# A change to a kernel

A Trainium2 kernel in raw Bass for eight cores. Each change is traced through the code before it is run; then its result is given, and at the end why.

## The inputs

From the reference program:

~~~python
kernel_name = 'mk_recurrent_d1_jaxref_1024_8783a4'
~~~

The reference program's inputs, by name, type and shape, before any split over the cores:

~~~text
L0_attn_x: float32 [8, 4096, 1024]
L0_attn_decay_logit: float32 [1024]
L0_attn_W: float32 [1024, 1024]
L0_attn_b: float32 [1024]
L0_attn_conv_w: float32 [1024, 1, 5]
L0_attn_conv_b: float32 [1024]
L0_ffn_cn_w1: float32 [1024, 1024]
L0_ffn_cn_b1: float32 [1024]
L0_ffn_cn_w2: float32 [1024, 512]
L0_ffn_cn_b2: float32 [512]
L0_ffn_cn_w3: float32 [512, 256]
L0_ffn_cn_b3: float32 [256]
L0_ffn_cn_w4: float32 [256, 1]
L0_ffn_cn_b4: float32 [1]
L0_ffn_gc_w1: float32 [1024, 512]
L0_ffn_gc_b1: float32 [512]
L0_ffn_gc_w2: float32 [512, 256]
L0_ffn_gc_b2: float32 [256]
L0_ffn_gc_w3: float32 [256, 1]
L0_ffn_gc_b3: float32 [1]
L0_ffn_adaptive_range: float32 [1]
~~~

## The kernel

This version passes the check below. Parts that the changes do not touch are left out, as marked.

~~~python
import numpy as np
from contextlib import ExitStack
import concourse.bass as bass
import concourse.mybir as mybir
from concourse.bass_utils import run_bass_kernel_spmd
F32 = mybir.dt.float32
BF16 = mybir.dt.bfloat16
AF = mybir.ActivationFunctionType
ALU = mybir.AluOpType
AX = mybir.AxisListType
P = 128
D = 1024
NCH = D // P
T = 4096
TT = 256
NT = T // TT
NB = T // P
EPS = 1e-5
N_CORES = 8
GROUPS = [(0,), (1,), (2, 3), (4, 5), (6, 7), (8, 9), (10, 11), (12, 13), (14,), (15,)]
def group_of(i):
    return [i in g for g in GROUPS].index(True)
SV_DL = 0
SV_BATT = 8
SV_CONVB = 16
SV_B1 = 24
SV_B2 = 32
SV_B3 = 36
SV_GB1 = 38
SV_GB2 = 42
SV_CW = 44
SV_W4 = 84
SV_G3 = 86
SV = 88
def build_nc():
    nc = bass.Bass("TRN2", target_bir_lowering=False)
    xt = nc.dram_tensor("x_t", [NT, P, NCH * TT], F32, kind="ExternalInput").ap()
    xr_h = nc.dram_tensor("x_n", [NT, P, 2 * D], F32, kind="ExternalInput").ap()
    wts_h = nc.dram_tensor("w_ret_t", [4, P, 2 * D], F32, kind="ExternalInput").ap()
    w1_h = nc.dram_tensor("cn_w1", [P, NCH, D], F32, kind="ExternalInput").ap()
    w2_h = nc.dram_tensor("cn_w2", [P, NCH, 512], F32, kind="ExternalInput").ap()
    w3_h = nc.dram_tensor("cn_w3", [P, 4, 256], F32, kind="ExternalInput").ap()
    g1_h = nc.dram_tensor("gc_w1", [P, NCH, 512], F32, kind="ExternalInput").ap()
    g2_h = nc.dram_tensor("gc_w2", [P, 4, 256], F32, kind="ExternalInput").ap()
    sv_h = nc.dram_tensor("svec", [P, SV], F32, kind="ExternalInput").ap()
    sr_h = nc.dram_tensor("srow", [1, 4], F32, kind="ExternalInput").ap()
    yt = nc.dram_tensor("y_t", [NT, P, NCH * TT], F32, kind="ExternalOutput").ap()
    scr = nc.dram_tensor("scr_stats", [NB * 2 * P], F32, kind="Internal").ap()
    uses = [0] * 8
    slot = {}
    held = [None] * 8
    def place(key, bank):
        slot[key] = (bank, uses[bank], held[bank])
        uses[bank] += 1
        held[bank] = key
# ... lines 56 to 101 left out
    with ExitStack() as ctx:
        e_ = ctx.enter_context
        def sb(name, shape, dt):
            return e_(nc.sbuf_tensor(name, shape, dt))
        def sem(name):
            return e_(nc.semaphore(name))
        wtsb = sb("wtsb", [P, NCH, D], BF16)
        w1b = sb("w1b", [P, NCH, D], BF16)
        wy = sb("wy", [P, 4, D], BF16)
        w2b = sb("w2b", [P, NCH, 512], BF16)
        w3b = sb("w3b", [P, 4, 256], BF16)
        w4b = sb("w4b", [P, 2, P], BF16)
        gw2b = sb("gw2b", [P, 4, 256], BF16)
        gw3b = sb("gw3b", [P, 2, P], BF16)
        diag = sb("diag", [P, 40, P], BF16)
        svec = sb("svec_s", [P, SV], F32)
        srb = sb("srb", [P, 4], F32)
        a_t = sb("a_t", [P, NCH], F32)
        a_s = sb("a_s", [P, NCH], F32)
        oma = sb("oma", [P, NCH], F32)
        bsum = sb("bsum", [P, NCH], F32)
# ... lines 123 to 126 left out
        carry = sb("carry", [P, NCH], F32)
        ones_f = sb("ones_f", [P, P], F32)
        sel = sb("sel", [P, 4], F32)
        gcvb = sb("gcvb", [P, NCH], BF16)
        gch1b = sb("gch1b", [P, 4], BF16)
        gch2b = sb("gch2b", [P, 2], BF16)
        bnst = sb("bnst", [P, 4, 2, 6], F32)
        sd = sb("sd", [P, NB], F32)
        stat = sb("stat", [P, NT, 2, 2], F32)
        mrT = [sb(f"mrT{i}", [P, 32], F32) for i in range(2)]
        rm = sb("rm", [P, NB], F32)
        rmsum = sb("rmsum", [P, 1], F32)
        MR = sb("MR", [P, 512], F32)
        xn = [sb(f"xn{i}", [P, NCH * TT], F32) for i in range(3)]
        xnb = [sb(f"xnb{i}", [P, NCH, TT + 4], BF16) for i in range(2)]
        scanb = sb("scanb", [P, NCH, TT], F32)
        svb = sb("svb", [P, NCH, TT], BF16)
        Us = sb("Us", [P, NCH, TT], F32)
        Vs = sb("Vs", [P, NCH, TT], F32)
        h1 = [sb(f"h1_{i}", [P, NCH, TT], BF16) for i in range(2)]
        h2 = [sb(f"h2_{i}", [P, 4, TT], BF16) for i in range(2)]
        h3 = [sb(f"h3_{i}", [P, 2, TT], BF16) for i in range(2)]
        pre = sb("pre", [P, 4, 2, TT], F32)
        tk = [sb(f"tk{i}", [P, TT], F32) for i in range(3)]
        kt = [sb(f"kt{i}", [P, TT], F32) for i in range(2)]
        al2 = sb("al2", [P, TT], F32)
        be2 = sb("be2", [P, TT], F32)
        al3, be3 = kt
        sv_ = [sb(f"sret{i}", [P, NCH * TT], F32) for i in range(2)]
        Zb = sb("Zb", [P, NCH * TT], F32)
        xsum = sb("xsum", [P, 4, TT], BF16)
        xr = [sb(f"xr{i}", [P, NCH * TT], F32) for i in range(2)]
        pb = [e_(nc.psum_tensor(f"pb{i}", [P, 512], F32)) for i in range(8)]
        gw1b = sv_[1][:].bitcast(BF16).rearrange("p (c m) -> p c m", c=NCH)
        vs_flat = Vs[:].rearrange("p c t -> p (c t)")
        ring = [xr[0], xr[1], Zb, vs_flat, xn[2]]
        z_sb = scanb[:, 0, :]
        spread = scanb[:].rearrange("p c t -> p (c t)")
        ident = Us[:, 0, 0:P]
        def ct(t):
            return t[:].rearrange("p (c t) -> p c t", c=NCH)
        def bl(t):
            return t[:, :].rearrange("p (b f) -> p b f", b=2)
        def by_tile(t):
            return t[:].rearrange("p (t b) -> p t b", b=2)
        s_small = sem("s_small")
        s_w1 = sem("s_w1")
        s_w2 = sem("s_w2")
        s_w3 = sem("s_w3")
        s_g1 = sem("s_g1")
        s_g2 = sem("s_g2")
# ... lines 178 to 187 left out
        s_full = [sem(f"s_full{i}") for i in range(8)]
        s_at = sem("s_at")
        s_set = sem("s_set")
        s_diag = sem("s_diag")
# ... lines 192 to 194 left out
        s_id = sem("s_id")
# ... lines 196 to 203 left out
        s_gd = sem("s_gd")
        s_ga = sem("s_ga")
        s_ln1 = sem("s_ln1")
        s_xn = sem("s_xn")
        s_cast = sem("s_cast")
        s_halo = sem("s_halo")
        s_scan = sem("s_scan")
        s_car = sem("s_car")
        s_sv = sem("s_sv")
        s_xs = sem("s_xs")
        s_sh = sem("s_sh")
        s_snap = sem("s_snap")
        s_ku = sem("s_ku")
# ... lines 217 to 224 left out
        s_ev = sem("s_ev")
# ... lines 226 to 230 left out
        block = e_(nc.Block())
        def emptied(key):
            if key == "gz":
                return s_gd, 2
# ... lines 235 to 251 left out
        def _(sync):
            sync.dma_start(out=svec[:], in_=sv_h).then_inc(s_small, 16)
            sync.dma_start(out=srb[:], in_=sr_h.broadcast_to([P, 4])).then_inc(s_small, 16)
            def ring_load(i):
                if i >= 5:
                    sync.wait_ge(s_z, i - 4)
                sync.dma_start(out=ring[i % 5][:, :], in_=xr_h[i]).then_inc(s_rl[i % 5], 16)
            def x_load(k):
                sync.dma_start(out=xn[k % 3][:], in_=xt[k]).then_inc(s_x[k % 3], 16)
            def w_load(i):
                if i >= 2:
                    sync.wait_ge(s_wc, i - 1)
                sync.dma_start(out=sv_[i % 2][:], in_=wts_h[i]).then_inc(s_wst[i % 2], 16)
            def mr_load(k):
                if k >= 3:
                    sync.wait_ge(s_xn, k)
                sync.wait_ge(s_scr, 128)
                sync.dma_start(
                    out=MR[:], in_=scr[k * 512:(k + 1) * 512].partition_broadcast(P)).then_inc(s_mr, 16)
            def mean_spread(k):
                sync.wait_ge(s_mr, 16 * (k - 1))
                sync.dma_start(out=ct(xn[k % 3]), in_=MR[:, 0:TT].unsqueeze(1).broadcast_to([P, NCH, TT])
                               ).then_inc(s_nm[k % 3], 16)
            ring_load(0)
            x_load(0)
            ring_load(1)
            ring_load(2)
            x_load(1)
            ring_load(3)
            ring_load(4)
# ... lines 282 to 285 left out
            w_load(2)
            ring_load(10)
            ring_load(11)
            w_load(3)
            for i in range(12, NT):
                ring_load(i)
            for h in range(2):
                sync.wait_ge(s_mrT, h + 1)
                dst = scr[h * 4096:(h + 1) * 4096].rearrange("(j i q) -> i j q", i=4, q=32)
                for i in range(4):
                    sync.dma_start(out=dst[i], in_=mrT[h][32 * i:32 * i + 32, :]).then_inc(s_scr, 16)
            mr_load(2)
            for k in range(NT):
                if k + 2 < NT:
                    if k == 0:
                        sync.wait_ge(s_z, 15)
                    else:
                        sync.wait_ge(s_out3, k)
                    mean_spread(k + 2)
                if k + 3 < NT:
                    mr_load(k + 3)
                if k == NT - 1:
                    sync.wait_ge(s_out3, NT - 2)
                    sync.dma_start(out=xn[(NT - 3) % 3][:], in_=xt[NT - 1]).then_inc(s_xl, 16)
                if k >= 1:
                    sync.wait_ge(s_xa[(k - 1) % 2], 16 * ((k - 1) // 2 + 1))
                    sync.dma_start(out=yt[k - 1], in_=xr[(k - 1) % 2][:]).then_inc(s_out[(k - 1) % 2], 16)
            for h in range(2):
                sync.wait_ge(s_fin, NT + h)
                sync.dma_start(
                    out=yt[NT - 1].rearrange("p (g h f) -> p g h f", g=2, h=2)[:, :, h, :],
                    in_=xr[(NT - 1) % 2][:].rearrange("p (g h f) -> p g h f", g=2, h=2)[:, :, h, :]
                ).then_inc(s_out[(NT - 1) % 2], 16)
            sync.wait_ge(s_out[0], 16 * (NT // 2))
            sync.wait_ge(s_out[1], 16 * (NT // 2 + 1))
        @block.gpsimd
        def _(pool):
            pool.dma_start(out=w1b[:], in_=w1_h).then_inc(s_w1, 16)
            pool.memset(ident, 1.0).then_inc(s_id, 1)
            pool.wait_ge(s_id, 1)
            pool.affine_select(out=ident, in_=ident, pattern=[[1, P]], compare_op=ALU.is_equal, fill=0.0,
                               base=0, channel_multiplier=-1).then_inc(s_id, 1)
            pool.wait_ge(s_small, 32)
            for i in range(40):
                d = pool.affine_select(
                    out=diag[:, i, :],
                    in_=svec[:, SV_CW + i:SV_CW + i + 1].broadcast_to([P, P]),
                    pattern=[[1, P]], compare_op=ALU.is_equal, fill=0.0,
                    base=0, channel_multiplier=-1)
            d.then_inc(s_diag, 1)
            def halo(k):
                if k + 1 < NT:
                    pool.wait_ge(s_xn, k + 2)
                    pool.tensor_copy(out=xnb[k % 2][:, :, TT + 2:TT + 4], in_=ct(xn[(k + 1) % 3])[:, :, 0:2])
                    if k >= 1:
                        pool.wait_ge(s_ev, 4 * k)
                    pool.tensor_copy(out=xnb[(k + 1) % 2][:, :, 0:2],
                                     in_=ct(xn[k % 3])[:, :, TT - 2:TT]).then_inc(s_halo, 1)
                else:
                    pool.wait_ge(s_ev, 4 * (k - 1))
                    pool.memset(xnb[k % 2][:, :, TT + 2:TT + 4], 0.0).then_inc(s_halo, 1)
            def add_x(k):
                pool.wait_ge(s_nm[k % 3], 16 * ((k - 2) // 3 + 1))
                pool.dma_start(out=xn[k % 3][:], in_=xt[k], accum_op=ALU.add).then_inc(s_xc[k % 3], 16)
            def add_residual(k):
                pool.wait_ge(s_fin, k + 1)
                pool.dma_start(out=xr[k % 2][:], in_=xt[k], accum_op=ALU.add).then_inc(s_xa[k % 2], 16)
            pool.memset(xnb[0][:, :, 0:2], 0.0)
            pool.wait_ge(s_r, 2)
            pool.dma_start(out=w2b[:], in_=w2_h).then_inc(s_w2, 16)
            pool.dma_start(out=w3b[:], in_=w3_h).then_inc(s_w3, 16)
            halo(0)
            pool.wait_ge(s_r, 4)
            pool.dma_start(out=gw2b[:], in_=g2_h).then_inc(s_g2, 16)
            pool.wait_ge(s_wc, 4)
            pool.dma_start(out=gw1b, in_=g1_h).then_inc(s_g1, 16)
            for k in range(NT):
                if k + 2 < NT:
                    add_x(k + 2)
                if k + 1 < NT:
                    halo(k + 1)
                if k >= 1:
                    add_residual(k - 1)
        @block.scalar
        def _(act):
            act.wait_ge(s_small, 32)
            act.activation(out=a_t[:], in_=svec[:, SV_DL:SV_DL + 8], func=AF.Tanh, scale=0.5).then_inc(s_at, 1)
            def filled(key):
                b, before, _ = slot[key]
                act.wait_ge(s_full[b], before + 1)
                return pb[b]
            def root(g):
                a, b = 2 * GROUPS[g][0], 2 * GROUPS[g][-1] + 2
                act.wait_ge(s_ve, g + 1)
                act.activation(out=sd[:, a:b], in_=sd[:, a:b], func=AF.Sqrt).then_inc(s_sq, 1)
            def cast_x(k):
                act.wait_ge(s_xn, k + 1)
                act.activation(out=xnb[k % 2][:, :, 2:TT + 2], in_=ct(xn[k % 3]), func=AF.Copy).then_inc(s_cast, 1)
            def cast_scan(k):
                act.wait_ge(s_scan, k + 1)
                act.activation(out=svb[:], in_=scanb[:], func=AF.Copy).then_inc(s_sv, 1)
            def gelu_u(k, j):
                bank = filled(("u", k, j))
                for m in (0, 1):
                    act.activation(out=h1[1][:, 2 * j + m, :], in_=bank[:, m * TT:(m + 1) * TT], func=AF.Gelu,
                                   bias=svec[:, SV_B1 + 2 * j + m:SV_B1 + 2 * j + m + 1]).then_inc(s_h1[0], 1)
            def snap(k, j):
                act.wait_ge(s_sh, 4 * k + j + 1)
                if k >= 1:
                    act.wait_ge(s_vr, 4 * (k - 1) + j + 1)
                act.activation(out=pb[slot[("v", k, j)][0]][:], in_=pb[slot[("u", k, j)][0]][:],
                               func=AF.Copy).then_inc(s_snap, 1)
            def keep_u(k, j):
                bank = filled(("u", k, j))
                if k >= 1:
                    act.wait_ge(s_pm, 8 * (k - 1) + 4 + j + 1)
                act.activation(out=Us[:, 2 * j:2 * j + 2, :], in_=bank[:].rearrange("p (c t) -> p c t", c=2),
                               func=AF.Copy).then_inc(s_ku, 1)
            def gelu_pre(k, c, j):
                n = 8 * k + 4 * (c - 1) + j
                act.wait_ge(s_pre, n + 1)
                for m in (0, 1):
                    act.activation(out=h1[0][:, 2 * j + m, :], in_=pre[:, n % 4, m, :], func=AF.Gelu,
                                   bias=svec[:, SV_B1 + 2 * j + m:SV_B1 + 2 * j + m + 1]).then_inc(s_h1[c], 1)
            def gelu2(k, c, d):
                bank = filled(("l2", k, c, d))
                for m in (0, 1):
                    e = 2 * d + m
                    act.activation(out=h2[c == 0][:, e, :], in_=bank[:, m * TT:(m + 1) * TT], func=AF.Gelu,
                                   bias=svec[:, SV_B2 + e:SV_B2 + e + 1]).then_inc(s_h2[c], 1)
            def gelu3(k, c):
                bank = filled(("l3", k, c))
                for m in (0, 1):
                    act.activation(out=h3[c == 0][:, m, :], in_=bank[:, m * TT:(m + 1) * TT], func=AF.Gelu,
                                   bias=svec[:, SV_B3 + m:SV_B3 + m + 1]).then_inc(s_h3[c], 1)
            def tanh_k(k, c):
                bank = filled(("l4", k, c))
                act.activation(out=tk[c][:], in_=bank[:, 0:TT], func=AF.Tanh, scale=0.5,
                               bias=half_b[:, 0:1]).then_inc(s_tk[c], 1)
            def evict(k, d):
                bank = filled(("a", k, d))
                if d == 0 and k >= 2:
                    act.wait_ge(s_fin, k - 1)
                for m in (0, 1):
                    e = 2 * d + m
                    a = act.activation(out=ct(sv_[k % 2])[:, e, :], in_=bank[:, m * TT:(m + 1) * TT],
                                       func=AF.Identity, bias=bsum[:, e:e + 1])
                a.then_inc(s_ev, 1)
            def tanh_out(k):
                act.wait_ge(s_out3, k + 1)
                act.activation(out=Zb[:], in_=Zb[:], func=AF.Silu).then_inc(s_tg, 1)
# ... lines 437 to 481 left out
            for k in range(NT):
# ... lines 483 to 497 left out
                if k + 1 < NT:
                    for j in range(4):
                        snap(k + 1, j)
                    gelu_pre(k, 2, 0)
                    gelu_u(k + 1, 0)
                    keep_u(k + 1, 0)
                    gelu_pre(k, 2, 1)
                    for j in range(1, 4):
                        gelu_u(k + 1, j)
                    keep_u(k + 1, 1)
                    gelu_pre(k, 2, 2)
                    gelu_pre(k, 2, 3)
                    gelu2(k + 1, 0, 0)
                    keep_u(k + 1, 2)
                    keep_u(k + 1, 3)
                    gelu2(k + 1, 0, 1)
                    cast_scan(k + 1)
                    gelu3(k + 1, 0)
                    gelu2(k, 2, 0)
                    tanh_k(k + 1, 0)
                else:
                    for j in range(4):
                        gelu_pre(k, 2, j)
                    gelu2(k, 2, 0)
                gelu2(k, 2, 1)
# ... lines 523 to 529 left out
        def _(dve):
# ... lines 531 to 544 left out
            def settle(inst):
                inst.then_inc(s_kd, 1)
                n_kd[0] += 1
                dve.wait_ge(s_kd, n_kd[0])
            def stats(g):
                for i in GROUPS[g]:
                    dve.wait_ge(s_rl[i % 5], 16 * (i // 5 + 1))
                    for b in range(2):
                        for h in range(2):
                            n = dve.bn_stats(out=bnst[:, 2 * (i % 2) + b, h, :],
                                             in_=bl(ring[i % 5])[:, b, h * 512:(h + 1) * 512])
                n.then_inc(s_bn, 1)
                dve.wait_ge(s_bn, g + 1)
                for i in GROUPS[g]:
                    for b in range(2):
                        n = dve.bn_aggr(out=stat[:, i, :, b], in_=bnst[:, 2 * (i % 2) + b, :, :])
                n.then_inc(s_ag, 1)
                dve.wait_ge(s_ag, g + 1)
                a, b = GROUPS[g][0], GROUPS[g][-1] + 1
                dve.tensor_scalar(out=by_tile(sd)[:, a:b, :], in0=stat[:, a:b, 1, :], scalar1=float(EPS),
                                  scalar2=None, op0=ALU.add).then_inc(s_ve, 1)
            def inverse(g):
                a, b = GROUPS[g][0], GROUPS[g][-1] + 1
                dve.wait_ge(s_sq, g + 1)
                dve.reciprocal(out=stat[:, a:b, 1, :], in_=by_tile(sd)[:, a:b, :]).then_inc(s_r, 1)
            def turn(h):
                dve.wait_ge(s_r, group_of(8 * h + 7) + 1)
                settle(dve.tensor_scalar(out=stat[:, 8 * h:8 * h + 8, 0, :], in0=stat[:, 8 * h:8 * h + 8, 0, :],
                                         scalar1=-1.0, scalar2=None, op0=ALU.mult))
                dve.transpose(out=mrT[h][:],
                              in_=stat[:, 8 * h:8 * h + 8, :, :].rearrange("p t s b -> p (t s b)")).then_inc(s_mrT, 1)
            def spread_out(k):
                dve.wait_ge(s_id, 2)
                if k == 0:
                    dve.tensor_copy(out=sel[:], in_=ident[:, 0:P:32])
                dve.wait_ge(s_r, group_of(k) + 1)
                for b in range(2):
                    for s in range(2):
                        n = 4 * k + 2 * b + s
                        i = dve.tensor_scalar(out=spread[:, n * P:(n + 1) * P], in0=ident,
                                              scalar1=stat[:, k, s, b:b + 1], scalar2=None, op0=ALU.mult)
                i.then_inc(s_spread, 1)
            def normalise(k):
                if k < 2:
                    x4 = xn[k % 3][:].rearrange("p (c b q) -> p c b q", c=NCH, b=2)
                    bank, before, _ = slot[("mr", k)]
                    dve.wait_ge(s_full[bank], before + 1)
                    mr4 = pb[bank][:].rearrange("p (b s q) -> p b s q", b=2, s=2)
                    dve.wait_ge(s_x[k % 3], 16)
                    dve.tensor_sub(out=x4, in0=x4,
                                   in1=mr4[:, :, 0, :].unsqueeze(1).broadcast_to([P, NCH, 2, P])).then_inc(s_ln1, 1)
                    dve.wait_ge(s_ln1, k + 1)
                    dve.tensor_mul(out=x4, in0=x4,
                                   in1=mr4[:, :, 1, :].unsqueeze(1).broadcast_to([P, NCH, 2, P])).then_inc(s_xn, 1)
                else:
                    dve.wait_ge(s_xc[k % 3], 16 * ((k - 2) // 3 + 1))
                    dve.tensor_mul(out=ct(xn[k % 3]), in0=ct(xn[k % 3]),
                                   in1=MR[:, TT:2 * TT].unsqueeze(1).broadcast_to([P, NCH, TT])).then_inc(s_xn, 1)
            def pair_sum(k):
                dve.wait_ge(s_cast, k + 1)
                if k >= 1:
                    dve.wait_ge(s_sh, 4 * k)
                x = xnb[k % 2]
                dve.tensor_add(out=xsum[:], in0=x[:, 0:4, 2:TT + 2], in1=x[:, 4:8, 2:TT + 2]).then_inc(s_xs, 1)
            def scan(k):
                dve.wait_ge(s_xn, max(k + 1, 2))
                if k >= 1:
                    dve.wait_ge(s_sv, k)
                    dve.wait_ge(s_car, k)
                for c in range(NCH):
                    s = dve.tensor_tensor_scan(
                        out=scanb[:, c, :], data0=a_s[:, c:c + 1].broadcast_to([P, TT]),
                        data1=ct(xn[k % 3])[:, c, :], initial=carry[:, c:c + 1], op0=ALU.mult, op1=ALU.add)
                s.then_inc(s_scan, 1)
                dve.wait_ge(s_scan, k + 1)
                dve.tensor_copy(out=carry[:], in_=scanb[:, :, TT - 1]).then_inc(s_car, 1)
            def scale_w(i):
                dve.wait_ge(s_wst[i % 2], 16 * (i // 2 + 1))
                for b in range(2):
                    c = 2 * i + b
                    w = dve.tensor_scalar(out=wtsb[:, c, :], in0=bl(sv_[i % 2])[:, b, :],
                                          scalar1=oma[:, c:c + 1], scalar2=None, op0=ALU.mult)
                w.then_inc(s_wc, 1)
            def halves(bank):
                return bank[:].rearrange("p (c t) -> p c t", c=2)
            def pair(t):
                return t[:].unsqueeze(1).broadcast_to([P, 2, TT])
            def whole(t):
                return t[:].unsqueeze(1).broadcast_to([P, NCH, TT])
            def coupling(c):
                return dve.tensor_scalar(out=tk[c][:], in0=tk[c][:], scalar1=c1col[:], scalar2=c0col[:],
                                         op0=ALU.mult, op1=ALU.add)
            def cycle1(k):
                dve.wait_ge(s_tk[0], k + 1)
                settle(coupling(0))
                def mul(j):
                    b, before, _ = slot[("v", k, j)]
                    dve.wait_ge(s_full[b], before + 1)
                    if k >= 1:
                        dve.wait_ge(s_h1[2], 8 * (k - 1) + 2 * j + 2)
                    dve.tensor_mul(out=pre[:, j, :, :], in0=pair(tk[0]), in1=halves(pb[b])).then_inc(s_pm, 1)
                def add(j, n):
                    dve.wait_ge(s_pm, 8 * k + j + n)
                    dve.wait_ge(s_ku, 4 * k + j + n)
                    p = pre[:, j:j + n, :, :].rearrange("p a b t -> p (a b) t")
                    dve.tensor_add(out=p, in0=p, in1=Us[:, 2 * j:2 * (j + n), :]).then_inc(s_pre, n)
# ... lines 651 to 657 left out
            def cycle2(k):
# ... lines 659 to 664 left out
                def v_mul(j):
                    if k >= 1:
                        dve.wait_ge(s_pre, 8 * k)
                    dve.tensor_mul(out=Vs[:, 2 * j:2 * j + 2, :], in0=pair(be2),
                                   in1=halves(pb[slot[("v", k, j)][0]])).then_inc(s_vr, 1)
                def u_mul(j, n):
                    dve.wait_ge(s_h1[1], 8 * k + 2 * (j + n))
                    dve.tensor_mul(out=pre[:, j:j + n, :, :].rearrange("p a b t -> p (a b) t"),
                                   in0=al2[:].unsqueeze(1).broadcast_to([P, 2 * n, TT]),
                                   in1=Us[:, 2 * j:2 * (j + n), :]).then_inc(s_pm, n)
                def add(j, n):
                    dve.wait_ge(s_vr, 4 * k + j + n)
                    dve.wait_ge(s_pm, 8 * k + 4 + j + n)
                    p = pre[:, j:j + n, :, :].rearrange("p a b t -> p (a b) t")
                    dve.tensor_add(out=p, in0=p, in1=Vs[:, 2 * j:2 * (j + n), :]).then_inc(s_pre, n)
# ... lines 680 to 689 left out
            def coefficients(k):
                dve.wait_ge(s_tk[2], k + 1)
                settle(coupling(2))
                dve.tensor_mul(out=kt[0][:], in0=tk[2][:], in1=be2[:])
                settle(dve.tensor_mul(out=kt[1][:], in0=tk[2][:], in1=al2[:]))
                dve.tensor_sub(out=al3[:], in0=al2[:], in1=kt[0][:])
                settle(dve.tensor_add(out=be3[:], in0=be2[:], in1=kt[1][:]))
            def rotate(k):
                x = xn[k % 3]
                dve.tensor_mul(out=ct(Zb), in0=whole(al3), in1=ct(x))
                dve.wait_ge(s_halo, k + 1)
                dve.wait_ge(s_cast, k + 1)
                dve.tensor_mul(out=ct(x), in0=whole(be3), in1=ct(x)).then_inc(s_zm, 1)
                dve.wait_ge(s_zm, k + 1)
                dve.tensor_add(out=ct(Zb)[:, 0:2, :], in0=ct(Zb)[:, 0:2, :], in1=ct(x)[:, 4:6, :])
                dve.tensor_sub(out=ct(Zb)[:, 2:4, :], in0=ct(Zb)[:, 2:4, :], in1=ct(x)[:, 6:8, :])
                dve.tensor_sub(out=ct(Zb)[:, 4:6, :], in0=ct(Zb)[:, 4:6, :], in1=ct(x)[:, 0:2, :])
                dve.tensor_add(out=ct(Zb)[:, 6:8, :], in0=ct(Zb)[:, 6:8, :],
                               in1=ct(x)[:, 2:4, :]).then_inc(s_out3, 1)
            def rotate_half(k, h):
                x = xn[k % 3]
                u, w = slice(2 * h, 2 * h + 2), slice(4 + 2 * h, 6 + 2 * h)
                both = [ct(b).rearrange("p (g h d) t -> p g h d t", g=2, h=2)[:, :, h, :, :] for b in (Zb, x)]
                def four(b):
                    return b[:].unsqueeze(1).unsqueeze(1).broadcast_to([P, 2, 2, TT])
                dve.tensor_mul(out=both[0], in0=four(al3), in1=both[1])
                dve.wait_ge(s_halo, k + 1)
                dve.wait_ge(s_cast, k + 1)
                dve.tensor_mul(out=both[1], in0=four(be3), in1=both[1]).then_inc(s_zm, 1)
                dve.wait_ge(s_zm, k + 1 + h)
                first, second = (ALU.add, ALU.subtract) if h == 0 else (ALU.subtract, ALU.add)
                dve.tensor_tensor(out=ct(Zb)[:, u, :], in0=ct(Zb)[:, u, :], in1=ct(x)[:, w, :], op=first)
                dve.tensor_tensor(out=ct(Zb)[:, w, :], in0=ct(Zb)[:, w, :], in1=ct(x)[:, u, :],
                                  op=second).then_inc(s_out3, 1)
            def finish_half(k, h):
                dve.wait_ge(s_tg, k + 1 + h)
                dve.wait_ge(s_ev, 4 * k + 4)
                g, s, x, o = [ct(b).rearrange("p (g h d) t -> p g h d t", g=2, h=2)[:, :, h, :, :]
                              for b in (Zb, sv_[k % 2], xn[(k - 2) % 3], xr[k % 2])]
                dve.tensor_mul(out=g, in0=g, in1=s).then_inc(s_f2, 1)
                dve.wait_ge(s_f2, h + 1)
                dve.wait_ge(s_xl, 16)
                dve.wait_ge(s_out[k % 2], 16 * (k // 2))
                dve.tensor_add(out=o, in0=g, in1=x).then_inc(s_fin, 1)
            def finish(k):
                dve.wait_ge(s_tg, k + 1)
                dve.wait_ge(s_ev, 4 * k + 4)
                if k >= 2:
                    dve.wait_ge(s_out[k % 2], 16 * (k // 2))
                dve.tensor_mul(out=xr[k % 2][:], in0=Zb[:], in1=sv_[k % 2][:]).then_inc(s_fin, 1)
# ... lines 740 to 750 left out
            dve.tensor_sub(out=w1b[:, 4:6, :], in0=w1b[:, 4:6, :], in1=w1b[:, 0:2, :])
            dve.tensor_sub(out=w1b[:, 2:4, :], in0=w1b[:, 2:4, :], in1=w1b[:, 6:8, :]).then_inc(s_wx, 1)
            pair_sum(0)
            stats(2)
            inverse(2)
            normalise(1)
            scan(0)
            stats(3)
            inverse(3)
            scale_w(0)
            scale_w(1)
            stats(4)
            inverse(4)
# ... lines 764 to 770 left out
            for g in range(7, 10):
                stats(g)
                inverse(g)
            turn(1)
            dve.wait_ge(s_r, len(GROUPS))
            settle(dve.tensor_mul(out=by_tile(rm), in0=stat[:, :, 0, :], in1=stat[:, :, 1, :]))
            dve.reduce_sum(out=rmsum[:], in_=rm[:], axis=AX.X)
            dve.wait_ge(s_sv, 1)
            dve.wait_ge(s_car, 1)
            dve.wait_ge(s_z, NT)
            dve.tensor_copy(out=z_sb, in_=pb[6][:, 0:256]).then_inc(s_gd, 1)
            dve.wait_ge(s_full[4], slot["gz"][1] + 1)
            dve.tensor_scalar(out=gcvb[:], in0=pb[4][:, 0:8], scalar1=pb[4][:, 8:9], scalar2=float(1.0 / T),
                              op0=ALU.add, op1=ALU.mult).then_inc(s_gd, 1)
# ... lines 785 to 788 left out
            for k in range(NT):
# ... lines 790 to 794 left out
                    pair_sum(k + 1)
                cycle2(k)
                if k + 1 < NT:
                    scan(k + 1)
                if k + 2 < NT:
                    normalise(k + 2)
                if k >= 1:
                    finish(k - 1)
            coefficients(NT - 1)
            rotate_half(NT - 1, 0)
            rotate_half(NT - 1, 1)
            finish_half(NT - 1, 0)
            finish_half(NT - 1, 1)
        @block.tensor
        def _(pe):
            def empty(key):
                b, _, before = slot[key]
                if before is not None:
                    pe.wait_ge(*emptied(before))
                return pb[b], s_full[b]
            def z_sum(i):
                pe.wait_ge(s_r, group_of(i) + 1)
                for b in range(2):
                    for q in range(4):
                        n = 2 * i + b
                        m = pe.matmul(out=pb[6][32 * q:32 * q + 32, 0:256],
                                      lhsT=stat[:, i, 1, b:b + 1].broadcast_to([P, 32]),
                                      rhs=bl(ring[i % 5])[:, b, q * 256:(q + 1) * 256],
                                      start=(n == 0), stop=(n == NB - 1))
                m.then_inc(s_z, 1)
            def spread_rows(k):
                bank, full = empty(("mr", k))
                pe.wait_ge(s_spread, k + 1)
                for n in range(4):
                    i = pe.matmul(out=bank[:, n * P:(n + 1) * P], lhsT=ones_f[:],
                                  rhs=spread[:, (4 * k + n) * P:(4 * k + n + 1) * P], start=True, stop=True)
                i.then_inc(full, 1)
            def product(bank, j, parts, first=True, whole_bank=False):
                for m in (0, 1):
                    e = slice((2 * j + m) * P, (2 * j + m + 1) * P)
                    for n, (w, x) in enumerate(parts):
                        i = pe.matmul(out=bank[:, m * TT:(m + 1) * TT], lhsT=w[:, e], rhs=x,
                                      start=(first and n == 0 and not (whole_bank and m == 1)),
                                      stop=(n == len(parts) - 1), skip_group_check=whole_bank)
                return i
            def y_net(k, j):
                b = slot[("v", k, j)][0]
                pe.wait_ge(s_snap, 4 * k + j + 1)
                x = xnb[k % 2]
                product(pb[b], j, [(wy[:, n, :], x[:, c, 2:TT + 2]) for n, c in enumerate((0, 1, 6, 7))],
                        first=False, whole_bank=True).then_inc(s_full[b], 1)
            def s_net(k, j):
                bank, _ = empty(("u", k, j))
                if j == 0:
                    pe.wait_ge(s_xs, k + 1)
                product(bank, j, [(w1b[:, c, :], xsum[:, n, :]) for n, c in enumerate((0, 1, 6, 7))],
                        whole_bank=True).then_inc(s_sh, 1)
            def u_net(k, j):
                bank, full = pb[slot[("u", k, j)][0]], s_full[slot[("u", k, j)][0]]
                pe.wait_ge(s_snap, 4 * k + j + 1)
                product(bank, j, [(w1b[:, c, :], xnb[k % 2][:, c, 2:TT + 2]) for c in range(2, 6)],
                        first=False, whole_bank=True).then_inc(full, 1)
            def layer2_half(k, c, d):
                bank, full = empty(("l2", k, c, d))
                for m in (0, 1):
                    e = 2 * d + m
                    for cc in range(NCH):
                        if e == 0 and cc % 2 == 0:
                            pe.wait_ge(s_h1[c], 8 * k + cc + 2)
                        i = pe.matmul(out=bank[:, m * TT:(m + 1) * TT], lhsT=w2b[:, cc, e * P:(e + 1) * P],
                                      rhs=h1[c == 0][:, cc, :], start=(cc == 0), stop=(cc == NCH - 1))
                i.then_inc(full, 1)
            def layer2(k, c):
                layer2_half(k, c, 0)
                layer2_half(k, c, 1)
            def layer3(k, c):
                bank, full = empty(("l3", k, c))
                for m in (0, 1):
                    for cc in range(4):
                        if m == 0 and cc % 2 == 0:
                            pe.wait_ge(s_h2[c], 4 * k + cc + 2)
                        i = pe.matmul(out=bank[:, m * TT:(m + 1) * TT], lhsT=w3b[:, cc, m * P:(m + 1) * P],
                                      rhs=h2[c == 0][:, cc, :], start=(cc == 0), stop=(cc == 3))
                i.then_inc(full, 1)
            def layer4(k, c):
                bank, full = empty(("l4", k, c))
                for cc in range(2):
                    pe.wait_ge(s_h3[c], 2 * k + cc + 1)
                    i = pe.matmul(out=bank[:, 0:TT], lhsT=w4b[:, cc, :], rhs=h3[c == 0][:, cc, :],
                                  start=(cc == 0), stop=(cc == 1))
                i.then_inc(full, 1)
            def attention(k, e):
                key = ("a", k, e // 2)
                bank, full = empty(key) if e % 2 == 0 else (pb[slot[key][0]], s_full[slot[key][0]])
                if e == 0:
                    pe.wait_ge(s_sv, k + 1)
                o = bank[:, (e % 2) * TT:(e % 2 + 1) * TT]
                for c in range(NCH):
                    pe.matmul(out=o, lhsT=wtsb[:, c, e * P:(e + 1) * P], rhs=svb[:, c, :],
                              start=(c == 0), stop=False)
                if e == 0:
                    pe.wait_ge(s_halo, k + 1)
                for t in range(5):
                    i = pe.matmul(out=o, lhsT=diag[:, e * 5 + t, :], rhs=xnb[k % 2][:, e, t:t + TT],
                                  start=False, stop=(t == 4))
                if e % 2 == 1:
                    i.then_inc(full, 1)
            def written(b):
                pe.matmul(out=pb[b][:], lhsT=ones_f[:], rhs=ones_f[:].unsqueeze(1).broadcast_to([P, 4, P]),
                          start=True, stop=True)
            pe.wait_ge(s_set, 1)
            for b in (1, 3, 5):
# ... lines 907 to 913 left out
            pe.wait_ge(s_wy, 1)
            pe.wait_ge(s_cast, 1)
            for j in range(3):
                s_net(0, j)
# ... lines 918 to 922 left out
            z_sum(3)
            pe.wait_ge(s_xn, 2)
            written(7)
            s_net(0, 3)
# ... lines 927 to 938 left out
            pe.wait_ge(s_wc, 4)
            pe.wait_ge(s_diag, 1)
            for e in range(4):
                attention(0, e)
# ... lines 943 to 950 left out
            for h in range(2):
                pe.matmul(out=bank[:, h:NCH:2], lhsT=z_sb[:, h * P:(h + 1) * P], rhs=sel[:], start=True, stop=True)
            pe.matmul(out=bank[:, 8:9], lhsT=ones_f[:], rhs=rmsum[:], start=True, stop=True).then_inc(full, 1)
            bank, full = empty("g1")
            pe.wait_ge(s_gd, 2)
# ... lines 956 to 977 left out
            for k in range(NT):
# ... lines 979 to 994 left out
                if k + 1 < NT:
                    pe.wait_ge(s_cast, k + 2)
                    for j in range(4):
                        s_net(k + 1, j)
# ... lines 999 to 1015 left out
def kernel(**inputs):
    x = np.asarray(inputs["L0_attn_x"], dtype=np.float32)
    W = np.asarray(inputs["L0_attn_W"], dtype=np.float32)
    svec = np.zeros((P, SV), dtype=np.float32)
    def col_layout(v, nch):
        return np.ascontiguousarray(np.asarray(v, dtype=np.float32).reshape(nch, P).T)
    svec[:, SV_DL:SV_DL + 8] = col_layout(inputs["L0_attn_decay_logit"], 8)
    svec[:, SV_BATT:SV_BATT + 8] = col_layout(inputs["L0_attn_b"], 8)
    svec[:, SV_CONVB:SV_CONVB + 8] = col_layout(inputs["L0_attn_conv_b"], 8)
    svec[:, SV_B1:SV_B1 + 8] = col_layout(inputs["L0_ffn_cn_b1"], 8)
    svec[:, SV_B2:SV_B2 + 4] = col_layout(inputs["L0_ffn_cn_b2"], 4)
    svec[:, SV_B3:SV_B3 + 2] = col_layout(inputs["L0_ffn_cn_b3"], 2)
    svec[:, SV_GB1:SV_GB1 + 4] = col_layout(inputs["L0_ffn_gc_b1"], 4)
    svec[:, SV_GB2:SV_GB2 + 2] = col_layout(inputs["L0_ffn_gc_b2"], 2)
    cw = np.asarray(inputs["L0_attn_conv_w"], np.float32).reshape(D, 5)
    svec[:, SV_CW:SV_CW + 40] = cw.reshape(NCH, P, 5).transpose(1, 0, 2).reshape(P, 40)
    svec[:, SV_W4:SV_W4 + 2] = col_layout(inputs["L0_ffn_cn_w4"], 2)
    svec[:, SV_G3:SV_G3 + 2] = col_layout(inputs["L0_ffn_gc_w3"], 2)
    srow = np.zeros((1, 4), dtype=np.float32)
    srow[0, 0] = np.asarray(inputs["L0_ffn_cn_b4"], np.float32).reshape(())
    srow[0, 1] = np.asarray(inputs["L0_ffn_gc_b3"], np.float32).reshape(())
    srow[0, 2] = np.asarray(inputs["L0_ffn_adaptive_range"], np.float32).reshape(())
    def w_layout(w, nch):
        w = np.asarray(w, np.float32)
        return np.ascontiguousarray(w.reshape(nch, P, w.shape[1]).transpose(1, 0, 2))
    common = {
        "w_ret_t": np.ascontiguousarray(
            W.T.reshape(4, 2, P, D).transpose(0, 2, 1, 3).reshape(4, P, 2 * D)),
        "cn_w1": w_layout(inputs["L0_ffn_cn_w1"], NCH),
        "cn_w2": w_layout(inputs["L0_ffn_cn_w2"], NCH),
# ... lines 1046 to 1068 left out
~~~

## The check

Each version is built for the chip and then run in the instruction-level simulator with its race detector on. The run must end, and the outputs must be finite and agree with the reference within bounds. A version can fail by a data race, a semaphore race, a deadlock, NaN or inf, wrong values, a read of memory that it has not written, or a refusal by the build. The simulator fills memory that was never written with NaN and refuses most reads of bytes that still belong to an earlier tile.

## Change 1, to the kernel above

~~~diff
--- before.py
+++ after.py
@@ -31,7 +31,8 @@
 SV_CW = 44
 SV_W4 = 84
 SV_G3 = 86
-SV = 88
+SV_C4 = 88
+SV = 120
 def build_nc():
     nc = bass.Bass("TRN2", target_bir_lowering=False)
     xt = nc.dram_tensor("x_t", [NT, P, NCH * TT], F32, kind="ExternalInput").ap()
@@ -111,9 +112,10 @@
         w2b = sb("w2b", [P, NCH, 512], BF16)
         w3b = sb("w3b", [P, 4, 256], BF16)
         w4b = sb("w4b", [P, 2, P], BF16)
-        gw2b = sb("gw2b", [P, 4, 256], BF16)
-        gw3b = sb("gw3b", [P, 2, P], BF16)
-        diag = sb("diag", [P, 40, P], BF16)
+        diag = sb("diag", [P, 16, P], BF16)
+        taps = sb("taps", [P, 32, 32], BF16)
+        fold = sb("fold", [P, 32], F32)
+        xq = sb("xq", [P, 4, NCH, TT], BF16)
         svec = sb("svec_s", [P, SV], F32)
         srb = sb("srb", [P, 4], F32)
         a_t = sb("a_t", [P, NCH], F32)
@@ -130,11 +132,8 @@
         gcvb = sb("gcvb", [P, NCH], BF16)
         gch1b = sb("gch1b", [P, 4], BF16)
         gch2b = sb("gch2b", [P, 2], BF16)
-        bnst = sb("bnst", [P, 4, 2, 6], F32)
-        sd = sb("sd", [P, NB], F32)
         stat = sb("stat", [P, NT, 2, 2], F32)
         mrT = [sb(f"mrT{i}", [P, 32], F32) for i in range(2)]
-        rm = sb("rm", [P, NB], F32)
         rmsum = sb("rmsum", [P, 1], F32)
         MR = sb("MR", [P, 512], F32)
         xn = [sb(f"xn{i}", [P, NCH * TT], F32) for i in range(3)]
@@ -160,6 +159,11 @@
         gw1b = sv_[1][:].bitcast(BF16).rearrange("p (c m) -> p c m", c=NCH)
         vs_flat = Vs[:].rearrange("p c t -> p (c t)")
         ring = [xr[0], xr[1], Zb, vs_flat, xn[2]]
+        gw2b = xsum
+        gw3b = h3[0][:, :, 0:P]
+        bnst = kt[0][:, 0:48].rearrange("p (a b c) -> p a b c", a=4, b=2)
+        sd = kt[1][:, 0:NB]
+        rm = kt[1][:, NB:2 * NB]
         z_sb = scanb[:, 0, :]
         spread = scanb[:].rearrange("p c t -> p (c t)")
         ident = Us[:, 0, 0:P]
@@ -168,7 +172,7 @@
         def bl(t):
             return t[:, :].rearrange("p (b f) -> p b f", b=2)
         def by_tile(t):
-            return t[:].rearrange("p (t b) -> p t b", b=2)
+            return t[:, :].rearrange("p (t b) -> p t b", b=2)
         s_small = sem("s_small")
         s_w1 = sem("s_w1")
         s_w2 = sem("s_w2")
@@ -207,6 +211,10 @@
         s_xn = sem("s_xn")
         s_cast = sem("s_cast")
         s_halo = sem("s_halo")
+        s_right = sem("s_right")
+        s_xq = [sem(f"s_xq{i}") for i in range(2)]
+        s_lead = sem("s_lead")
+        s_fold = sem("s_fold")
         s_scan = sem("s_scan")
         s_car = sem("s_car")
         s_sv = sem("s_sv")
@@ -272,6 +280,20 @@
                 sync.wait_ge(s_mr, 16 * (k - 1))
                 sync.dma_start(out=ct(xn[k % 3]), in_=MR[:, 0:TT].unsqueeze(1).broadcast_to([P, NCH, TT])
                                ).then_inc(s_nm[k % 3], 16)
+            def quads(k, h):
+                if k >= 1:
+                    key = ("a", k - 1, 2 * h + 1)
+                    sync.wait_ge(s_full[slot[key][0]], slot[key][1] + 1)
+                    sync.wait_ge(s_halo, k)
+                else:
+                    sync.wait_ge(s_lead, 1)
+                sync.wait_ge(s_cast, k + 1)
+                for q in range(4):
+                    w = TT if q < 3 else TT - 1
+                    for r in range(4):
+                        sync.dma_start(out=xq[32 * q:32 * q + 32, r, 4 * h:4 * h + 4, 0:w],
+                                       in_=xnb[k % 2][32 * r:32 * r + 32, 4 * h:4 * h + 4, q:q + w]
+                                       ).then_inc(s_xq[h], 16)
             ring_load(0)
             x_load(0)
             ring_load(1)
@@ -289,6 +311,8 @@
             w_load(3)
             for i in range(12, NT):
                 ring_load(i)
+            quads(0, 0)
+            quads(0, 1)
             for h in range(2):
                 sync.wait_ge(s_mrT, h + 1)
                 dst = scr[h * 4096:(h + 1) * 4096].rearrange("(j i q) -> i j q", i=4, q=32)
@@ -296,12 +320,16 @@
                     sync.dma_start(out=dst[i], in_=mrT[h][32 * i:32 * i + 32, :]).then_inc(s_scr, 16)
             mr_load(2)
             for k in range(NT):
+                if k + 1 < NT:
+                    quads(k + 1, 0)
                 if k + 2 < NT:
                     if k == 0:
                         sync.wait_ge(s_z, 15)
                     else:
                         sync.wait_ge(s_out3, k)
                     mean_spread(k + 2)
+                if k + 1 < NT:
+                    quads(k + 1, 1)
                 if k + 3 < NT:
                     mr_load(k + 3)
                 if k == NT - 1:
@@ -326,43 +354,48 @@
             pool.affine_select(out=ident, in_=ident, pattern=[[1, P]], compare_op=ALU.is_equal, fill=0.0,
                                base=0, channel_multiplier=-1).then_inc(s_id, 1)
             pool.wait_ge(s_small, 32)
-            for i in range(40):
-                d = pool.affine_select(
+            for i in range(16):
+                c = SV_CW + 5 * (i // 2) + 3 + i % 2
+                pool.affine_select(
                     out=diag[:, i, :],
-                    in_=svec[:, SV_CW + i:SV_CW + i + 1].broadcast_to([P, P]),
+                    in_=svec[:, c:c + 1].broadcast_to([P, P]),
                     pattern=[[1, P]], compare_op=ALU.is_equal, fill=0.0,
                     base=0, channel_multiplier=-1)
-            d.then_inc(s_diag, 1)
+            pool.wait_ge(s_id, 2)
+            pool.tensor_add(out=fold[:], in0=ident[:, 0:32], in1=ident[:, 32:64]).then_inc(s_fold, 1)
+            for q in (2, 3):
+                pool.wait_ge(s_fold, q - 1)
+                pool.tensor_add(out=fold[:], in0=fold[:], in1=ident[:, 32 * q:32 * q + 32]).then_inc(s_fold, 1)
+            pool.wait_ge(s_fold, 3)
+            pool.tensor_mul(out=taps[:], in0=fold[:].unsqueeze(1).broadcast_to([P, 32, 32]),
+                            in1=svec[:, SV_C4:SV_C4 + 32].unsqueeze(2).broadcast_to([P, 32, 32])).then_inc(s_diag, 1)
+            pool.memset(xq[:, :, :, TT - 1:TT], 0.0)
             def halo(k):
-                if k + 1 < NT:
-                    pool.wait_ge(s_xn, k + 2)
-                    pool.tensor_copy(out=xnb[k % 2][:, :, TT + 2:TT + 4], in_=ct(xn[(k + 1) % 3])[:, :, 0:2])
-                    if k >= 1:
-                        pool.wait_ge(s_ev, 4 * k)
-                    pool.tensor_copy(out=xnb[(k + 1) % 2][:, :, 0:2],
-                                     in_=ct(xn[k % 3])[:, :, TT - 2:TT]).then_inc(s_halo, 1)
-                else:
-                    pool.wait_ge(s_ev, 4 * (k - 1))
-                    pool.memset(xnb[k % 2][:, :, TT + 2:TT + 4], 0.0).then_inc(s_halo, 1)
+                pool.wait_ge(s_xn, k + 1)
+                if k >= 1:
+                    pool.wait_ge(s_ev, 4 * k)
+                pool.tensor_copy(out=xnb[(k + 1) % 2][:, :, 0:2],
+                                 in_=ct(xn[k % 3])[:, :, TT - 2:TT]).then_inc(s_halo, 1)
             def add_x(k):
                 pool.wait_ge(s_nm[k % 3], 16 * ((k - 2) // 3 + 1))
                 pool.dma_start(out=xn[k % 3][:], in_=xt[k], accum_op=ALU.add).then_inc(s_xc[k % 3], 16)
             def add_residual(k):
                 pool.wait_ge(s_fin, k + 1)
                 pool.dma_start(out=xr[k % 2][:], in_=xt[k], accum_op=ALU.add).then_inc(s_xa[k % 2], 16)
-            pool.memset(xnb[0][:, :, 0:2], 0.0)
+            pool.memset(xnb[0][:, :, 0:2], 0.0).then_inc(s_lead, 1)
             pool.wait_ge(s_r, 2)
             pool.dma_start(out=w2b[:], in_=w2_h).then_inc(s_w2, 16)
             pool.dma_start(out=w3b[:], in_=w3_h).then_inc(s_w3, 16)
             halo(0)
             pool.wait_ge(s_r, 4)
+            pool.wait_ge(s_sh, 4)
             pool.dma_start(out=gw2b[:], in_=g2_h).then_inc(s_g2, 16)
             pool.wait_ge(s_wc, 4)
             pool.dma_start(out=gw1b, in_=g1_h).then_inc(s_g1, 16)
             for k in range(NT):
                 if k + 2 < NT:
                     add_x(k + 2)
-                if k + 1 < NT:
+                if k + 2 < NT:
                     halo(k + 1)
                 if k >= 1:
                     add_residual(k - 1)
@@ -397,6 +430,8 @@
                                func=AF.Copy).then_inc(s_snap, 1)
             def keep_u(k, j):
                 bank = filled(("u", k, j))
+                if k == 0:
+                    act.wait_ge(s_fold, 3)
                 if k >= 1:
                     act.wait_ge(s_pm, 8 * (k - 1) + 4 + j + 1)
                 act.activation(out=Us[:, 2 * j:2 * j + 2, :], in_=bank[:].rearrange("p (c t) -> p c t", c=2),
@@ -501,12 +536,11 @@
                     gelu_pre(k, 2, 0)
                     gelu_u(k + 1, 0)
                     keep_u(k + 1, 0)
-                    gelu_pre(k, 2, 1)
                     for j in range(1, 4):
                         gelu_u(k + 1, j)
                     keep_u(k + 1, 1)
-                    gelu_pre(k, 2, 2)
-                    gelu_pre(k, 2, 3)
+                    for j in range(1, 4):
+                        gelu_pre(k, 2, j)
                     gelu2(k + 1, 0, 0)
                     keep_u(k + 1, 2)
                     keep_u(k + 1, 3)
@@ -600,6 +634,15 @@
                     dve.wait_ge(s_xc[k % 3], 16 * ((k - 2) // 3 + 1))
                     dve.tensor_mul(out=ct(xn[k % 3]), in0=ct(xn[k % 3]),
                                    in1=MR[:, TT:2 * TT].unsqueeze(1).broadcast_to([P, NCH, TT])).then_inc(s_xn, 1)
+            def right_edge(k):
+                if k >= 2:
+                    dve.wait_ge(s_ev, 4 * (k - 1))
+                if k + 1 < NT:
+                    dve.wait_ge(s_xn, k + 2)
+                    dve.tensor_copy(out=xnb[k % 2][:, :, TT + 2:TT + 4],
+                                    in_=ct(xn[(k + 1) % 3])[:, :, 0:2]).then_inc(s_right, 1)
+                else:
+                    dve.memset(xnb[k % 2][:, :, TT + 2:TT + 4], 0.0).then_inc(s_right, 1)
             def pair_sum(k):
                 dve.wait_ge(s_cast, k + 1)
                 if k >= 1:
@@ -697,7 +740,7 @@
             def rotate(k):
                 x = xn[k % 3]
                 dve.tensor_mul(out=ct(Zb), in0=whole(al3), in1=ct(x))
-                dve.wait_ge(s_halo, k + 1)
+                dve.wait_ge(s_halo, min(k + 1, NT - 1))
                 dve.wait_ge(s_cast, k + 1)
                 dve.tensor_mul(out=ct(x), in0=whole(be3), in1=ct(x)).then_inc(s_zm, 1)
                 dve.wait_ge(s_zm, k + 1)
@@ -713,7 +756,7 @@
                 def four(b):
                     return b[:].unsqueeze(1).unsqueeze(1).broadcast_to([P, 2, 2, TT])
                 dve.tensor_mul(out=both[0], in0=four(al3), in1=both[1])
-                dve.wait_ge(s_halo, k + 1)
+                dve.wait_ge(s_halo, min(k + 1, NT - 1))
                 dve.wait_ge(s_cast, k + 1)
                 dve.tensor_mul(out=both[1], in0=four(be3), in1=both[1]).then_inc(s_zm, 1)
                 dve.wait_ge(s_zm, k + 1 + h)
@@ -754,6 +797,7 @@
             stats(2)
             inverse(2)
             normalise(1)
+            right_edge(0)
             scan(0)
             stats(3)
             inverse(3)
@@ -774,7 +818,7 @@
             turn(1)
             dve.wait_ge(s_r, len(GROUPS))
             settle(dve.tensor_mul(out=by_tile(rm), in0=stat[:, :, 0, :], in1=stat[:, :, 1, :]))
-            dve.reduce_sum(out=rmsum[:], in_=rm[:], axis=AX.X)
+            dve.reduce_sum(out=rmsum[:], in_=rm, axis=AX.X)
             dve.wait_ge(s_sv, 1)
             dve.wait_ge(s_car, 1)
             dve.wait_ge(s_z, NT)
@@ -798,6 +842,8 @@
                     scan(k + 1)
                 if k + 2 < NT:
                     normalise(k + 2)
+                if k + 1 < NT:
+                    right_edge(k + 1)
                 if k >= 1:
                     finish(k - 1)
             coefficients(NT - 1)
@@ -891,12 +937,18 @@
                 o = bank[:, (e % 2) * TT:(e % 2 + 1) * TT]
                 for c in range(NCH):
                     pe.matmul(out=o, lhsT=wtsb[:, c, e * P:(e + 1) * P], rhs=svb[:, c, :],
-                              start=(c == 0), stop=False)
+                              start=(c == 0), stop=False, skip_group_check=True)
+                if e % 4 == 0:
+                    pe.wait_ge(s_xq[e // 4], 256 * (k + 1))
+                for r in range(4):
+                    pe.matmul(out=o[32 * r:32 * r + 32, :], lhsT=taps[:, 4 * e + r, :], rhs=xq[:, r, e, :],
+                              start=False, stop=False, skip_group_check=True)
                 if e == 0:
-                    pe.wait_ge(s_halo, k + 1)
-                for t in range(5):
-                    i = pe.matmul(out=o, lhsT=diag[:, e * 5 + t, :], rhs=xnb[k % 2][:, e, t:t + TT],
-                                  start=False, stop=(t == 4))
+                    pe.wait_ge(s_right, k + 1)
+                pe.matmul(out=o[:, TT - 1:TT], lhsT=diag[:, 2 * e, :], rhs=xnb[k % 2][:, e, TT + 2:TT + 3],
+                          start=False, stop=False, skip_group_check=True)
+                i = pe.matmul(out=o, lhsT=diag[:, 2 * e + 1, :], rhs=xnb[k % 2][:, e, 4:TT + 4],
+                              start=False, stop=True, skip_group_check=True)
                 if e % 2 == 1:
                     i.then_inc(full, 1)
             def written(b):
@@ -1029,6 +1081,7 @@
     svec[:, SV_GB2:SV_GB2 + 2] = col_layout(inputs["L0_ffn_gc_b2"], 2)
     cw = np.asarray(inputs["L0_attn_conv_w"], np.float32).reshape(D, 5)
     svec[:, SV_CW:SV_CW + 40] = cw.reshape(NCH, P, 5).transpose(1, 0, 2).reshape(P, 40)
+    svec[:, SV_C4:SV_C4 + 32] = cw[:, 0:4].reshape(NCH, 4, 32, 4).transpose(3, 2, 0, 1).reshape(P, 32)
     svec[:, SV_W4:SV_W4 + 2] = col_layout(inputs["L0_ffn_cn_w4"], 2)
     svec[:, SV_G3:SV_G3 + 2] = col_layout(inputs["L0_ffn_gc_w3"], 2)
     srow = np.zeros((1, 4), dtype=np.float32)
~~~

### Trace

1. The hunks in order.
- `SV` 88 to 120, new `SV_C4`.
- New `taps`, `fold`, `xq`; `diag` shrinks to 16 blocks; `gw2b`, `gw3b`, `bnst`, `sd`, `rm` lose their own tensors.
- Aliases: `gw2b = xsum`, `gw3b` in `h3[0]`, `bnst` in `kt[0]`, `sd` and `rm` in `kt[1]`; `by_tile` takes an AP.
- New semaphores `s_right`, `s_xq[2]`, `s_lead`, `s_fold`.
- Sync: `quads(k, h)` before the loop and inside it.
- Pool: 16 diagonals, fold, taps, memset of `xq`; `halo` keeps only the left edge; a wait on `s_sh` before `gw2b`.
- Scalar: `keep_u(0, j)` waits on `s_fold`; `gelu_pre(k, 2, 1)` moves later.
- Vector: `right_edge`; `rotate` and `rotate_half` wait on `min(k + 1, NT - 1)`.
- Tensor: five taps become four 32-column matmuls, one single-column matmul and one full matmul. Host: fills `SV_C4`.

2. Arithmetic. `fold[p, m]` sums four 32-column pieces of the identity, so it is 1 where p % 32 = m. The host's `transpose(3, 2, 0, 1)` gives row 32·tap + m and column 4·e + r, and `taps[:, 4 * e + r, :]` is read with that index. `xq[32q+m, r, e, t]` is `xnb[32r+m, e, t+q]`, so the product for r lands on partitions 32r to 32r+31 with taps 0 to 3. For q = 3 the width is 255 (columns 3 to 257), and the missing product at t = 255 needs column 258: `xnb[k % 2][:, e, TT + 2:TT + 3]` with `diag[:, 2 * e, :]`, built from `5 * (i // 2) + 3`. Tap 4 is the odd diagonal on columns 4 to 259. All five taps are present once.

3. Is column 255 of `xq` on partitions 96 to 127 ever NaN? `pool.memset(xq[:, :, :, TT - 1:TT], 0.0)` writes it, and no q = 3 DMA touches it afterwards. Could that memset overwrite a q < 3 DMA? The memset precedes the `xnb[0]` memset that raises `s_lead`, and `quads(0, h)` waits for it. Each Q7 core works its instructions in order and completion needs all eight, as the Trainium skill's GPSIMD page states. The order holds.

4. PSUM. `c == 0` has `start=True` over 256 columns of all quadrants, so later matmuls with `start=False` add. The 32-partition outputs start at 0, 32, 64 and 96, legal column tiles with all 128 rows; `z_sum` uses the same form. The Trainium skill's PSUM page lets different column tiles access one bank and makes bits per quadrant and column, so they accumulate properly. The odd e starts after the even e has ended, so the cleared bits harm nothing.

5. `s_xq` counts: 16 DMAs of 16 make 256 per call. PE waits for 256 at k = 0, 2048 at k = 7, 4096 at k = 15. Can DMAs of k+1 fill the count of k? `quads(k+1, h)` first waits for `("a", k, 2h+1)` full, produced after PE passed that count. The same wait protects `xq` from overwrite. Only full counts are used, as the DMA page requires.

6. DMA sources. Left columns for tile k come from `halo(k-1)`, and `s_halo >= k` is awaited; the body by `s_cast >= k + 1`; tile 0 by `s_lead`. Right columns 258 and 259 are not in these DMAs. A later `cast_x(k+2)` follows use of tile k through PE and the evictions: the cast's own unseen position in the Scalar loop is unchanged, and the DMA finished before the attention matmuls it feeds.

7. `halo` and `right_edge`. `halo(k)` writes the left edge of tile k+1 after `s_ev >= 4k`, so tile k-1 is done with that buffer. Calls are `halo(0)` and `halo(1)` to `halo(14)`, 15 in all, which agrees with `min(k + 1, NT - 1)`. `right_edge(k)` waits for `s_ev >= 4(k-1)`: k = 2 needs 4, k = 15 needs 56, both meaning the previous user of the buffer is evicted. In iteration k, `right_edge(k+1)` follows `normalise(k+2)`, which gives `s_xn` its k+3. Its `s_ev >= 4k` equals what `finish(k-1)` next to it already awaits. PE reads after `s_right >= k + 1`, with tile 15 zeroed by the memset.

8. Overwrites of `xn`. `mean_spread(k+2)` writes the slot of tile k-1 after `s_out3 >= k`; `rotate(k-1)` had awaited `s_halo >= k`, so Pool's read is over, and the right-edge read is earlier Vector work.

9. Aliases. `gw2b` and `xsum` are both [P, 4, 256] bf16. The load waits for `s_sh >= 4`, so all four `s_net(0, j)` have read `xsum`. `pair_sum(1)` comes in the loop after gate results are expected in `c1col` and `c0col`; the setting of those is left out. `gw3b` sits in `h3[0]`, first rewritten by `gelu3(0, 1)` for a layer-3 bank. `bnst` is 4·2·6 = 48 floats; `sd` and `rm` take 64 of 256. The shown rewrite of `kt` is in `coefficients`, after the last statistics. Ident: `fold` reads `Us` and `keep_u(0, j)` waits for `s_fold >= 3`.

10. Space per partition: removed 6144 (diag) + 2048 + 512 + 192 + 128 + 128 = 9152; added 2048 + 128 + 16384 + 128 = 18688; net 9536. The printed tensors come to 202880 before and 212416 after, against about 212,800. The margin is about 400 bytes for four unseen lines and any padding; columns such as `half_b`, `c1col` and `c0col` are [P, 1]-sized in use. It is thin but positive on the printed lines.

11. Scalar reorder. `keep_u(k+1, 1)` waits for `s_pm >= 8k + 6`, given by `u_mul`, which needs `s_h1[1]` and not `s_h1[2]`. The old order already ran `gelu_u(k+1, 1..3)` and `keep_u(k+1, 1)` before `gelu_pre(k, 2, 2)`, so no circle forms through layer 2 of cycle 2.

12. Deadlock in the loop. `quads(k+1, 0)` stands before `mean_spread(k+2)`, so `normalise(k+2)` now needs attention(k, 0..3). Those need `scan(k)` and `right_edge(k)`, both in Vector iteration k-1, and xq of tile k, issued one trip earlier. `quads(k+1, 1)` needs attention(k, 7), but stands after `mean_spread(k+2)`; the `mr_load(k+3)` that follows serves `normalise(k+3)`, which already depends through `halo(k+1)` on tile k being evicted.

13. Deadlock at the start. `quads(0, 0)` stands behind `ring_load(15)`, which waits for `s_z >= 11`, so `z_sum(10)` must precede attention(0, 0) on PE. Attention(0) stands after `pe.wait_ge(s_wc, 4)`, which itself needs `w_load(3)` behind `ring_load(11)`, hence `z_sum(6)` before it. Whether `z_sum(7)` to `z_sum(10)` precede is in left-out lines; this remains open, with no printed line making the circle.

14. Weighing. Data, counts and buffer reuse close. The riskiest new access is the reuse of `xq`, closed by `sync.wait_ge(s_full[slot[key][0]], slot[key][1] + 1)`. The leftover risks are the start order of step 13 first, then the thin space. The forecast is a pass, with a hang as the main alternative.

Verdict before the run: it passes the check (chance of passing: 68 in 100).

### Result

The version passed the check.

## Why change 1 passed

A near version failed with a data race:

~~~text
RaceCondition: Single-core race (core 0)
WRITE(Us) without proper synchronization with prior op READ(Us) which is Pool instruction #24, but this WRITE is only synchronized with Pool instructions through #7.
Prior Instruction I-844 :  PL TensorTensor out=[dt.float32@fold_set:[[32, 128], [1, 32]]] in=[dt.float32@Us_set:[[2048, 128], [1, 32]], dt.float32@Us_set+32:[[2048, 128], [1, 32]]] op=AluOpType.add  update:S[s_fold]++1
Current Instruction I-986 : ACT Activation out=[dt.float32@Us_set:[[2048, 128], [1, 512]]] in=[dt.float32@pb0_set:[[512, 128], [1, 512]], 0, 1, 0] func=ActivationFunctionType.Copy  update:S[s_ku]++1
~~~

From that version to this one:

~~~diff
--- before.py
+++ after.py
@@ -312,4 +312,6 @@
             for i in range(12, NT):
                 ring_load(i)
+            quads(0, 0)
+            quads(0, 1)
             for h in range(2):
                 sync.wait_ge(s_mrT, h + 1)
@@ -318,6 +320,4 @@
                     sync.dma_start(out=dst[i], in_=mrT[h][32 * i:32 * i + 32, :]).then_inc(s_scr, 16)
             mr_load(2)
-            quads(0, 0)
-            quads(0, 1)
             for k in range(NT):
                 if k + 1 < NT:
@@ -431,4 +431,6 @@
             def keep_u(k, j):
                 bank = filled(("u", k, j))
+                if k == 0:
+                    act.wait_ge(s_fold, 3)
                 if k >= 1:
                     act.wait_ge(s_pm, 8 * (k - 1) + 4 + j + 1)
~~~

The easiest place to break is the identity. `ident = Us[:, 0, 0:P]` is only a view of `Us`, and the change adds new late readers of it: `fold` is built from `ident[:, 0:32]` and the other three pieces, on Pool, after 16 diagonals. `keep_u(0, 0)` on Scalar then overwrites those bytes with `Us[:, 2 * j:2 * j + 2, :]`.

In the near version nothing ordered that write after the reads. Its message names exactly this pair: I-844, a Pool add that reads `Us_set` and `Us_set+32` and raises `s_fold`, and I-986, a Scalar Copy from `pb0_set` into 512 columns of `Us_set`. The write was synchronised only through Pool instruction #7, while the read is #24.

The passing version adds `if k == 0:` with `act.wait_ge(s_fold, 3)`. The three adds raise `s_fold` to 3, the last one reads the last piece, and `taps` reads `fold` rather than `ident`, so no Pool read of `ident` remains. The rule is in the code and the message: a write to aliased bytes by another engine must be synchronised with the reads before it, here by a wait for the last reader's increment. The move of `quads(0, 0)` and `quads(0, 1)` has no part in this message.

The trace in hindsight. The forecast was right. Step 9 closed the decisive place: "`fold` reads `Us` and `keep_u(0, j)` waits for `s_fold >= 3`". Step 14 ranked the reuse of `xq` as riskiest, though the near version broke at the identity.

The recount agrees: 202880 and 212416 bytes for the printed tensors, 256 per `quads` call and 4096 at the end, 15 calls of `halo`, `s_pm` at 8k + 6. Steps 6, 9, 10 and 13 leaned partly on left-out lines. The pass settles, for the simulator, the start order that step 13 left open and the space that step 10 left thin. Behaviour on a chip: not run.

To carry over. When a change adds readers of a view that shares bytes with a buffer written later, as `ident` in `Us`, find the first overwrite and check that it is ordered after all of the new reads, as here by a wait for the count raised by the last of them.
